# A change to a kernel

A Trainium2 kernel in raw Bass. Each change is traced through the code before it is run; then its result is given, and at the end why.

## The inputs

From the reference program:

~~~python
kernel_name = 'mk_xattn_ffn_d1_seqx_r4_1a51a3'
~~~

The reference program's inputs, by name, type and shape:

~~~text
x: float32 [4, 512, 512]
ctx_2048: float32 [4, 512, 512]
L0_xattn_Wh: float32 [4, 128, 128]
L0_xattn_wg_w: float32 [512, 512]
L0_xattn_wo_w: float32 [512, 512]
L0_xattn_gn_gamma: float32 [512]
L0_xattn_gn_beta: float32 [512]
L0_ffn_Wg: float32 [16, 512]
L0_ffn_W1: float32 [16, 352, 512]
L0_ffn_W3: float32 [16, 352, 512]
L0_ffn_W2: float32 [16, 512, 352]
L0_ffn_Ws1: float32 [704, 512]
L0_ffn_Ws3: float32 [704, 512]
L0_ffn_Ws2: float32 [512, 704]
~~~

## The kernel

This version passes the check below. Parts that the changes do not touch are left out, as marked.

~~~python
from contextlib import ExitStack
import concourse.bass as bass
from concourse import mybir
ALU = mybir.AluOpType
ACT = mybir.ActivationFunctionType
F32 = mybir.dt.float32
F32R = mybir.dt.float32r
BF16 = mybir.dt.bfloat16
I32 = mybir.dt.int32
U32 = mybir.dt.uint32
AX = mybir.AxisListType.X
P = 128
B, S, D = 4, 512, 512
H, HD = 4, 128
KT = D // P
ST = S // P
Q = 32
NQ = P // Q
TOK = B * S
NT = TOK // P
E, G, TOPG, TOPK = 16, 4, 2, 4
EG = E // G
INTER = 352
IC = 3
N_SHARED = 2
XR = 4
XG = 4
GR = 4
NW = E + N_SHARED
W13 = KT * 2 * INTER
WCOL = W13 + IC * D
NR = TOK * TOPK // P + E
NRP = NR + 4
PIECE = WCOL // NT
LN_EPS, GN_EPS = 1e-5, 1e-3
OUT = -1e30
LAG, PACE = 3, 5
C_ID, C_UP, C_ONE = 0, 128, 256
C_IOTA, C_CAP, C_LT, C_LG, C_TILE, C_KDEC = 384, 400, 416, 672, 688, 768
C_EPS = 784
C_ALL = 786
# ... lines 42 to 45 left out
def pipeline(eng, tiles, parts, ramp=2, ring=2, each_pass=None):
# ... lines 47 to 52 left out
        for ahead, fn in parts:
# ... lines 54 to 68 left out
def stream(eng, phases, aheads, ring, ramp=2):
# ... lines 70 to 72 left out
        for i, ahead in enumerate(aheads):
# ... lines 74 to 77 left out
    at = -max(0, most)
    for p, (tiles, looped, fns, each_pass) in enumerate(phases):
# ... lines 80 to 85 left out
        if hi > lo:
# ... lines 87 to 94 left out
            at = hi
# ... lines 96 to 98 left out
def xattn_moe(nc, x, heads, wg, wo, gn, wr, wexp, tables, qdecay, out):
    outer = ExitStack()
    with outer:
        def psum(name, shape, dt):
            return outer.enter_context(nc.psum_tensor(name, shape, dt))
        def sem(name):
            return outer.enter_context(nc.semaphore(name))
        def keep(name, shape, dt):
            return outer.enter_context(nc.sbuf_tensor(name, shape, dt))
        const = keep("const", [P, C_ALL], F32)
        cbf = keep("cbf", [P, 2, P], BF16)
# ... lines 110 to 112 left out
        raw = keep("raw", [P, 2, WCOL], F32)
        logits = keep("logits", [P, NT, E], F32)
        ident = const[:, C_ID:C_ID + P]
        ones = const[:, C_ONE:C_ONE + P]
        with ExitStack() as front:
            wg_hi = front.enter_context(nc.sbuf_tensor("wg_hi", [P, KT, D], F32R))
            wg_lo = front.enter_context(nc.sbuf_tensor("wg_lo", [P, KT, D], F32R))
        with ExitStack() as early:
            def sb1(name, shape, dt):
                return early.enter_context(nc.sbuf_tensor(name, shape, dt))
# ... lines 123 to 125 left out
            at_sb = sb1("at_sb", [P, AT_COL], F32)
            g_sb = sb1("g_sb", [P, HD], F32)
            qdec = sb1("qdec", [P, H, S], F32)
            ctx_sum = sb1("ctx_sum", [P, B], F32)
            gate_out = sb1("gate_out", [P, 2, D], F32)
# ... lines 131 to 136 stand in the diff
            wo_lo = late.enter_context(nc.sbuf_tensor("wo_lo", [P, KT, D], F32R))
        whi = keep("whi", [P, 2, WCOL], F32R)
        wlo = keep("wlo", [P, 2, WCOL], F32R)
        raw_all, whi_all, wlo_all = (w[:, :, :].rearrange("p a n -> p (a n)") for w in (raw, whi, wlo))
        with ExitStack() as front:
            xn_hi = front.enter_context(nc.sbuf_tensor("xn_hi", [P, 2, KT, P], F32R))
            xn_lo = front.enter_context(nc.sbuf_tensor("xn_lo", [P, 2, KT, P], F32R))
        with ExitStack() as mid:
            def sb2(name, shape, dt):
                return mid.enter_context(nc.sbuf_tensor(name, shape, dt))
# ... lines 147 to 158 left out
            sd1 = sb2("sd1", [P, 2, 2], F32)
            st3 = sb2("st3", [P, NT, H, 6], F32)
            mv3 = sb2("mv3", [P, NT, 2], F32)
            sd3 = sb2("sd3", [P, 3, NT], F32)
# ... lines 163 to 196 stand in the diff
        gath = raw[:, :, :].rearrange("p a n -> p (a n)")[:, 0:GR * TOPK * D].rearrange("p (r k n) -> p r k n", r=GR, k=TOPK)
        ps = psum("ps", [P, 8, 512], F32)
        gate_d = nc.dram_tensor("gate_d", [TOK, D], F32, kind="Internal").ap()
        xn_d = nc.dram_tensor("xn_d", [TOK, D], F32, kind="Internal").ap()
        xslot_d = nc.dram_tensor("xslot_d", [NR * P, D], F32, kind="Internal").ap()
# ... lines 202 to 204 left out
        w1_loaded = [sem(f"w1_loaded{c}") for c in range(KT)]
        x_loaded = [sem(f"x_loaded{r}") for r in range(XR)]
        cbf_ready, zero_ready, zeroed = sem("cbf_ready"), sem("zero_ready"), sem("zeroed")
# ... lines 208 to 210 left out
        wg_high, wg_low, warm = sem("wg_high"), sem("wg_low"), sem("warm")
# ... lines 212 to 222 left out
        o_normed, o_gamma, o_beta, gated = (sem(n) for n in ("o_normed", "o_gamma", "o_beta", "gated"))
        a_tr, a_xT, a_lo, a_mm = (sem(n) for n in ("a_tr", "a_xT", "a_lo", "a_mm"))
        wo_high, wo_low = sem("wo_high"), sem("wo_low")
        x1_ready, l_stats, l_aggr, l_std, l_rstd, xn_ready = (sem(n) for n in ("x1_ready", "l_stats", "l_aggr", "l_std", "l_rstd", "xn_ready"))
        b_tr, b_xT, r_mm, r_ready = (sem(n) for n in ("b_tr", "b_xT", "r_mm", "r_ready"))
        xn_stored = [sem(f"xn_stored{r}") for r in range(XR)]
        rt, rt_low, rt_exp, rt_sel, rt_mm, rt_slots, rt_done = (sem(n) for n in ("rt", "rt_low", "rt_exp", "rt_sel", "rt_mm", "rt_slots", "rt_done"))
        raw_loaded = [sem(f"raw_loaded{p}") for p in range(2)]
        first_hi, first_lo, w_hi = (sem(n) for n in ("first_hi", "first_lo", "w_hi"))
        w13_ready, w2_ready = sem("w13_ready"), sem("w2_ready")
# ... lines 233 to 236 left out
        silu, h_ready, h_tr, h_hi, h_lo, h_pad = (sem(n) for n in ("silu", "h_ready", "h_tr", "h_hi", "h_lo", "h_pad"))
# ... lines 238 to 254 left out
        def _(sp):
# ... lines 256 to 279 left out
            def load_gate(t, r, turn):
# ... lines 281 to 283 left out
            def load_x3(t, r, turn):
                if type(t) is not int or t >= 2:
                    sp.wait_ge(x1_ready, t - 1)
                sp.dma_start(xin[:, r % 2, :], rows(x, r * ST + turn)).then_inc(x3_loaded[r % 2], 16)
            def store_xn(t, r, turn):
                sp.wait_ge(xn_ready, t + 1)
                sp.dma_start(rows(xn_d, t), xr[:, r, :]).then_inc(xn_stored[r], 16)
            def load_tile(base, src):
                def fn(t, r, turn):
                    sp.wait_ge(x_tr, base + t + 1)
                    blocks = rows(src, t).rearrange("(c i) (q n) -> i q c n", i=Q, q=NQ)
                    for q in range(NQ):
                        sp.dma_start(xg[q * Q:(q + 1) * Q, r, :].rearrange("i (c n) -> i c n", c=NQ),
# ... lines 297 to 308 stand in the diff
            def next_tile(t, r, turn):
                if type(t) is not int or t >= XG:
                    load_tile(0, xn_d)(t, r, turn)
            def store_y(t, r, turn):
                p = r % 2
                sp.wait_ge(y_out, 2 + NT + t + 1)
                sp.dma_start(rows(yslot_d, t), ysb[:, p, :]).then_inc(y_stored[p], 16)
            def store_out(t, r, turn):
                sp.wait_ge(y_out, 2 + NT + NR + t + 1)
                sp.wait_ge(comb, TOPK * (t + 1))
                sp.dma_start(rows(out, r * ST + turn), x1[:, t, :]).then_inc(out_stored[r % 2], 16)
# ... lines 320 to 331 left out
        def _(pool):
# ... lines 333 to 358 left out
            def split(o, p, half, before):
                up, down = slice(0, W13), slice(W13, WCOL)
# ... lines 361 to 366 left out
                pool.tensor_copy(whi[:, p, down], raw[:, p, down]).then_inc(w_hi, 1)
                hold(pool, w_hi, 2 * o - 2)
                pool.tensor_tensor(wlo[:, p, down], raw[:, p, down], whi[:, p, down].bitcast(F32), ALU.subtract).then_inc(w2_ready, 1)
            def next_raw(o, p):
                hold(pool, w13_ready, o + 1)
                hold(pool, w2_ready, o + 1)
                pool.dma_start(raw[:, p, :], wexp[bass.ds(o + 2, 1), :, :].rearrange("a p n -> p (a n)")).then_inc(raw_loaded[p], 16)
            def affine(t, p, half):
                hold(pool, o_normed, t + 1)
                pool.tensor_tensor(o_sb[:, bass.ds(t, 1), :], o_sb[:, bass.ds(t, 1), :], gn_sb[:, 0:1, :], ALU.mult).then_inc(o_gamma, 1)
                hold(pool, o_gamma, t + 1)
# ... lines 378 to 384 stand in the diff
            pool.wait_ge(zeroed, 16 * (NR // 8))
            for t in range(NT):
                if t == XR:
                    pool.wait_ge(rt_slots, 2)
                if t == NT - XR:
                    pool.wait_ge(first_lo, 2 * NT)
                    pool.dma_start(raw[:, 1, :], wexp[3, :, :]).then_inc(raw_loaded[1], 16)
                pool.wait_ge(scat_loaded[t % XR], 16 * (t // XR + 1))
                if t >= 2:
                    pool.wait_ge(scattered[(t - 2) % XR], 16 * TOPK * ((t - 2) // XR + 1))
# ... lines 395 to 420 left out
        def _(act):
# ... lines 422 to 482 left out
            def norm_ahead(t, p, half):
# ... lines 484 to 486 left out
            def first_high(slot):
                def fn(t, p, half):
                    if slot and type(t) is int and t == 0:
                        act.wait_ge(raw_loaded[1], 16)
                    act.activation(whi[:, slot, bass.ds(t * PIECE, PIECE)], raw[:, slot, bass.ds(t * PIECE, PIECE)], ACT.Copy).then_inc(first_hi, 1)
                return fn
            def evac_a(t, p, half):
# ... lines 494 to 497 left out
            def evac_b(t, p, half):
                act.wait_ge(b_tr, t + 1)
                if type(t) is not int or t >= 2:
                    act.wait_ge(r_mm, t - 1)
                act.activation(xT2[:, p, :, :], ps[:, 4 + p, :], ACT.Copy).then_inc(b_xT, 1)
# ... lines 503 to 513 stand in the diff
                return fn
            def x_high(base):
                def fn(t, p, half):
                    act.wait_ge(x_tr, XG + base + t + 1)
# ... lines 518 to 523 stand in the diff
                    act.wait_ge(mm2, base + t)
                    act.activation(hhi[:, :], ps[:, 4, 0:IC * P], ACT.Copy).then_inc(h_hi, 1)
                return fn
            def y_evac(t, p, half):
                act.wait_ge(mm2, NT + t + 1)
# ... lines 529 to 535 stand in the diff
            def exponents(t, p, half):
                if type(t) is int and t == 5:
# ... lines 538 to 544 stand in the diff
        def _(pe):
            pe.sem_inc(s1_tr, XR)
            pe.sem_inc(s1_mm, 2)
            pe.sem_inc(mm1, 2)
            pe.wait_ge(c_loaded, 16)
            def transposes(dst, src, n, done):
                for k in range(n):
                    mm = pe.transpose(dst[:, k * P:(k + 1) * P], src[:, k * P:(k + 1) * P], ident)
                mm.then_inc(done, 1)
# ... lines 554 to 560 left out
            def gate_1(t, r, turn):
# ... lines 562 to 564 left out
                for k in range(KT):
# ... lines 566 to 569 left out
                    mm = pe.matmul(ps[:, 2 + p, :], xn_lo[:, p, k, :], wg_hi[:, k, :], start=False, stop=(k == KT - 1))
# ... lines 571 to 626 left out
            def tr_a(t, r, turn):
# ... lines 628 to 632 left out
            def proj(t, r, turn):
# ... lines 634 to 639 left out
                for k in range(KT):
                    pe.matmul(ps[:, 2 + p, :], xT[:, p, k, :], wo_hi[:, k, :], start=(k == 0), stop=False)
                    pe.matmul(ps[:, 2 + p, :], xT[:, p, k, :], wo_lo[:, k, :], start=False, stop=False)
                    mm = pe.matmul(ps[:, 2 + p, :], xT_lo[:, p, k, :], wo_hi[:, k, :], start=False, stop=(k == KT - 1))
                mm.then_inc(a_mm, 1)
            def tr_b(t, r, turn):
                p = r % 2
                pe.wait_ge(xn_ready, t + 1)
                if type(t) is not int or t >= 2:
                    pe.wait_ge(b_xT, t - 1)
                transposes(ps[:, 4 + p, :], xr[:, r, :], KT, b_tr)
            def router(t, r, turn):
                p = r % 2
                pe.wait_ge(b_xT, t + 1)
                if type(t) is not int or t >= 2:
                    pe.wait_ge(r_ready, t - 1)
                elif t == 0:
                    pe.wait_ge(o_ready, ST * H)
# ... lines 658 to 674 stand in the diff
                    a, need = which(t, 2 + r)
                    pe.wait_ge(x_lo, base + t + 1)
                    pe.wait_ge(h_ready, base + t)
                    if base == NT and type(t) is int and t == NR - 1:
                        pe.sem_inc(mm1, 1)
# ... lines 680 to 685 stand in the diff
                            wh, wl = whi[:, a, c:c + INTER], wlo[:, a, c:c + INTER]
                            pe.matmul(ps[:, 2 + m, 0:INTER], xh, wh, start=(k == 0), stop=False)
                            pe.matmul(ps[:, 2 + m, 0:INTER], xh, wl, start=False, stop=False)
# ... lines 689 to 694 stand in the diff
                    a, need = which(t, (r + 2) % XG)
                    pe.wait_ge(h_lo, base + t + 1)
                    if base == NT and type(t) is int and t == NR - 1:
                        pe.wait_ge(y_out, base + t + 1)
                        pe.sem_inc(mm2, 1)
                        return
                    pe.wait_ge(w2_ready, need)
                    pe.wait_ge(y_out, base + t + 1)
                    for k in range(IC):
# ... lines 704 to 708 left out
                        mm = pe.matmul(ps[:, 5 + p, :], hl, wh, start=False, stop=(k == IC - 1))
                    mm.then_inc(mm2, 1)
                return fn
            def tr_h(base):
                def fn(t, p, half):
                    if base == 0 and type(t) is int and t == 0:
                        pe.wait_ge(h_pad, 1)
                    pe.wait_ge(h_ready, base + t + 1)
                    pe.wait_ge(h_lo, base + t)
                    transposes(ps[:, 4, :], hx[:, :], IC, h_tr)
                return fn
            words = []
            def load_words(j):
                words[:] = [pe.value_load(packed[0:1, bass.ds(j + i, 1)], min_val=0, max_val=32 ** XG - 1) for i in range(2)]
            def routed(t, entry):
                if type(t) is int:
                    need = pe.value_load(order[0:1, t:t + 1], min_val=2, max_val=E + 1)
# ... lines 726 to 733 stand in the diff
        @block.vector
        def _(dve):
            def norm_1(t, r, turn):
                p = r % 2
# ... lines 738 to 802 left out
            def rstd_o(i):
                mine = slice(B * i, B * (i + 1))
# ... lines 805 to 827 left out
            def gate_ahead(t, r, turn):
                p, half = r % 2, 2 * turn + r // 2
                if type(t) is not int or t >= 1:
                    gate_o(t, p, half)
            def a_low(t, r, turn):
                p, half = r % 2, 2 * turn + r // 2
# ... lines 834 to 845 stand in the diff
                dve.wait_ge(x3_loaded[p], 16 * (half + 1))
                dve.tensor_tensor(x1[:, bass.ds(t, 1), :], ps[:, 2 + p:3 + p, :], xin[:, p:p + 1, :], ALU.add).then_inc(x1_ready, 1)
                hold(dve, x1_ready, t + 1)
                dve.bn_stats(st1[:, p, :], x1[:, bass.ds(t, 1), :]).then_inc(l_stats, 1)
                hold(dve, l_stats, t + 1)
                dve.bn_aggr(mv1[:, p, :], st1[:, p, :]).then_inc(l_aggr, 1)
            def norm_x2(t, r, turn):
                p, half = r % 2, 2 * turn + r // 2
# ... lines 854 to 858 left out
                if type(t) is not int or t >= XR:
                    dve.wait_ge(xn_stored[r], 16 * turn)
                dve.tensor_scalar(xr[:, r:r + 1, :], x1[:, bass.ds(t, 1), :], mv1[:, p, 0:1], sd1[:, p, 1:2],
                                  ALU.subtract, ALU.mult).then_inc(xn_ready, 1)
            def keep_logits(t, r, turn):
# ... lines 864 to 875 stand in the diff
                ins.then_inc(rt, 1)
                dve.wait_ge(rt, steps[0])
            def h_mult(base):
                def fn(t, p, half):
                    dve.wait_ge(silu, base + t + 1)
                    dve.wait_ge(h_tr, base + t)
                    dve.tensor_tensor(hx[:, 0:INTER], ps[:, 3, 0:INTER], sg[:, :], ALU.mult).then_inc(h_ready, 1)
                return fn
            def x_turn(base):
                def fn(t, r, turn):
                    p = r % 2
                    dve.wait_ge(xg_loaded[r], 16 * NQ * (base // XG + turn + 1))
                    if base or type(t) is not int or t >= 2:
                        dve.wait_ge(x_lo, base + t - 1)
                    dve.transpose(ps[:, p, :], xg[:, r, :].rearrange("p (c k j) -> p k c j", c=NQ, k=KT)).then_inc(x_tr, 1)
                return fn
            def x_low(base):
                def fn(t, r, turn):
                    p = r % 2
                    dve.wait_ge(x_hi, base + t + 1)
                    dve.tensor_tensor(xlo[:, p, :], ps[:, p, :], xhi[:, p, :].bitcast(F32), ALU.subtract).then_inc(x_lo, 1)
                return fn
            def h_low(base):
                def fn(t, p, half):
                    dve.wait_ge(h_hi, base + t + 1)
                    dve.tensor_tensor(hlo[:, :], ps[:, 4, 0:IC * P], hhi[:, :].bitcast(F32), ALU.subtract).then_inc(h_lo, 1)
                return fn
            def add_shared(base):
              def fn(t, r, turn):
                p = r % 2
                dve.wait_ge(mm2, base + t + 1)
                dve.tensor_tensor(x1[:, bass.ds(t, 1), :], x1[:, bass.ds(t, 1), :], ps[:, 5 + p:6 + p, :], ALU.add).then_inc(y_out, 1)
              return fn
            mine = gsc[:, :, :, None].to_broadcast([P, NT, G, G])
            other = gsc[:, :, None, :].to_broadcast([P, NT, G, G])
            beats = gcmp[:, 0, :, :]
# ... lines 912 to 941 stand in the diff
                step(dve.tensor_tensor(tc, ntile[:, 1, :, None].to_broadcast([P, E, E]),
                                       const[:, None, C_CAP:C_CAP + E].to_broadcast([P, E, E]), ALU.is_gt))
                step(dve.tensor_reduce(ntile[:, 0, :], tc, AX, ALU.add))
                step(dve.tensor_tensor(tc, ntile[:, 0, None, :].to_broadcast([P, E, E]),
                                       const[:, C_LT:C_LT + E * E].rearrange("p (a b) -> p a b", a=E), ALU.mult))
# ... lines 947 to 959 stand in the diff
                dve.tensor_tensor(top8f[:, :, 0:TOPK], top8[:, :, 0:TOPK], first.to_broadcast([P, NT, TOPK]), ALU.subtract).then_inc(rt_low, 1)
            def r_weights():
                dve.wait_ge(rt_exp, 2)
                step(dve.tensor_reduce(total[:, 0, :], score[:, :, :], AX, ALU.add))
                step(dve.reciprocal(total[:, 1, :], total[:, 0, :]))
                step(dve.tensor_tensor(top8[:, :, 0:TOPK], top8f[:, :, 0:TOPK], total[:, 1, :, None].to_broadcast([P, NT, TOPK]), ALU.mult))
            def r_tables():
                step(dve.tensor_tensor(ntile[0:1, 0, :], ntile[0:1, 0, :], ntile[0:1, 1, :], ALU.add))
                step(dve.tensor_tensor(ecmp[:, :, :], ntile[0:1, 0, None, :].to_broadcast([1, NR, E]),
                                       const[0:1, C_TILE:C_TILE + NR, None].to_broadcast([1, NR, E]), ALU.is_le))
                step(dve.tensor_reduce(tabf[:, 0:NR], ecmp[:, :, :], AX, ALU.add))
                step(dve.tensor_scalar(tabf[:, 0:NR], tabf[:, 0:NR], float(E - 1), 2.0, ALU.min, ALU.add))
                step(dve.tensor_scalar(tabf[:, NRP:NRP + E], ntile[0:1, 1, :], float(NT), None, ALU.add))
                step(dve.memset(tabf[:, NR:NRP], 0.0))
            def r_packed():
                step(dve.tensor_copy(order[:, :], tabf[:, :]))
                n = NR // XG
                entry = [tabf[:, i:i + XG * (n - 1) + 1:XG] for i in range(2, 2 + XG)]
                step(dve.scalar_tensor_tensor(packf[:, :], entry[3], 32.0, entry[2], ALU.mult, ALU.add))
                step(dve.scalar_tensor_tensor(packf[:, :], packf[:, :], 32.0, entry[1], ALU.mult, ALU.add))
# ... lines 980 to 1012 stand in the diff
                dve.wait_ge(mm2, NT + NR + t + 1)
                if issued["comb"]:
                    dve.wait_ge(comb, issued["comb"])
                dve.tensor_tensor(x1[:, t:t + 1, :], x1[:, t:t + 1, :], ps[:, 5 + p:6 + p, :], ALU.add).then_inc(y_out, 1)
                issued["y_out"] += 1
            def combine(quarter):
                def fn(s, r, turn):
                    begin, end = (max(0, min(TOPK * NT, ((4 * u + v) - 4 * LAG) * PACE // 4)) for u, v in ((s, quarter), (s, quarter + 1)))
                    for n in range(begin, end):
                        t, k = n // TOPK, n % TOPK
                        if k == 0:
                            dve.wait_ge(gathered[t % GR], 16 * TOPK * (t // GR + 1))
                        dve.wait_ge(y_out, issued["y_out"])
                        if n:
                            dve.wait_ge(comb, n)
                        dve.scalar_tensor_tensor(x1[:, t:t + 1, :], gath[:, t % GR, k:k + 1, :], top8[:, t:t + 1, k],
# ... lines 1029 to 1035 stand in the diff
            dve.sem_inc(w2_ready, 1)
            stream(dve, [(NR, True, (x_turn(NT), None, x_low(NT), None, h_mult(NT), None, None, h_low(NT), None), None),
                         (NT, False, (x_turn(NT + NR), combine(0), x_low(NT + NR), combine(1), h_mult(NT + NR), add_last, combine(2),
                                      h_low(NT + NR), combine(3)), None)], (2, 0, 1, 0, 0, -1, 0, 0, 0), XG)
def constants():
# ... lines 1041 to 1072 left out
        up = np.stack([blocked(w1), blocked(w3)], axis=2)
        down = np.zeros((IC * P, D), w2.dtype)
# ... lines 1075 to 1093 left out
~~~

## The check

Each version is built for the chip and then run in the instruction-level simulator with its race detector on. The run must end, and the outputs must be finite and agree with the reference within bounds. A version can fail by a data race, a semaphore race, a deadlock, NaN or inf, wrong values, a read of memory that it has not written, or a refusal by the build. The simulator fills memory that was never written with NaN and refuses most reads of bytes that still belong to an earlier tile. The race detector takes semaphore waits and drains, with what follows from them, as order. Queue order serves between TensorE's matmuls and transposes, except in the row-tile case below; on another engine it does not order a compute instruction's write after an earlier compute instruction's read, whatever the distance. It also counts as data races, when nothing orders them, two engines on one PSUM bank and 32-partition quadrant, reads included; two matmuls from different row tiles of one tiling mode into one bank and quadrant; and two Pool instructions in which different Q7 cores both read or both write the same 16 partitions, the cores being counted from each operand's start partition. A wait on an engine's compute instruction covers its earlier compute instructions. Most reads of SBUF or PSUM bytes last written under another tensor's name are refused, padding included.

## Change 1, to the kernel above

~~~diff
--- before.py
+++ after.py
@@ -131,6 +131,20 @@
             w_sum, v_sum = gate_out[:, 0, :], gate_out[:, 1, :]
             wg_sb = sb1("wg_sb", [P, KT, D], F32)
             xq = sb1("xq", [P, XR, D], F32)
+        with ExitStack() as routing:
+            routing.enter_context(nc.sbuf_tensor("whi_first", [P, WCOL], F32))
+            def sb4(name, shape, dt):
+                return routing.enter_context(nc.sbuf_tensor(name, shape, dt))
+            gsc = sb4("gsc", [P, NT, G], F32)
+            gcmp = sb4("gcmp", [P, 2, NT, G * G], F32)
+            gkeep = sb4("gkeep", [P, NT, G], F32)
+            masked = sb4("masked", [P, NT, E], F32)
+            top8i = sb4("top8i", [P, NT, 8], U32)
+            onehot = sb4("onehot", [P, NT, TOPK * E], F32)
+            sel = sb4("sel", [P, NT * E], BF16)
+            tcmp = sb4("tcmp", [P, E * E], F32)
+            slot = sb4("slot", [P, NT * E], F32)
+            pick = sb4("pick", [P, NT, TOPK * E], F32)
         with ExitStack() as late:
             late.enter_context(nc.sbuf_tensor("heads_keep", [P, KT * D + B * S + 2 * HCOL + AT_COL + HD + H * S + B + 2 * D], F32))
             wo_hi = late.enter_context(nc.sbuf_tensor("wo_hi", [P, KT, D], F32R))
@@ -163,34 +177,24 @@
         def sb3(name, shape, dt):
             return keep(name, shape, dt)
         xg = sb3("xg", [P, XG, D], F32)
+        xhi = sb3("xhi", [P, 2, KT * P], F32R)
+        xlo = sb3("xlo", [P, 2, KT * P], F32R)
+        top8 = sb3("top8", [P, NT, 8], F32)
+        top8f = sb3("top8f", [P, NT, 8], F32)
+        score = sb3("score", [P, NT, E], F32)
         total = sb3("total", [P, 2, NT], F32)
-        score = sb3("score", [P, NT, E], F32)
-        gsc = sb3("gsc", [P, NT, G], F32)
-        gcmp = sb3("gcmp", [P, 2, NT, G * G], F32)
-        gkeep = sb3("gkeep", [P, NT, G], F32)
-        masked = sb3("masked", [P, NT, E], F32)
-        top8 = sb3("top8", [P, NT, 8], F32)
-        top8i = sb3("top8i", [P, NT, 8], U32)
-        top8f = sb3("top8f", [P, NT, 8], F32)
-        onehot = sb3("onehot", [P, NT, TOPK * E], F32)
-        sel = sb3("sel", [P, NT * E], BF16)
-        tcmp = sb3("tcmp", [P, E * E], F32)
+        hx = sb3("hx", [P, IC * P], F32)
+        hhi = sb3("hhi", [P, IC * P], F32R)
+        hlo = sb3("hlo", [P, IC * P], F32R)
+        sg = sb3("sg", [P, INTER], F32)
         ntile = sb3("ntile", [P, 2, E], F32)
-        slot = sb3("slot", [P, NT * E], F32)
-        pick = sb3("pick", [P, NT, TOPK * E], F32)
         slotf = sb3("slotf", [P, NT * TOPK], F32)
         sloti = sb3("sloti", [P, NT * TOPK], I32)
-        ecmp = sb3("ecmp", [1, NR, E], F32)
         tabf = sb3("tabf", [1, NRP + E], F32)
         order = sb3("order", [1, NRP + E], I32)
         packf = sb3("packf", [1, NR // XG], F32)
         packed = sb3("packed", [1, NR // XG], I32)
-        xhi = sb3("xhi", [P, 2, KT * P], F32R)
-        xlo = sb3("xlo", [P, 2, KT * P], F32R)
-        sg = sb3("sg", [P, INTER], F32)
-        hx = sb3("hx", [P, IC * P], F32)
-        hhi = sb3("hhi", [P, IC * P], F32R)
-        hlo = sb3("hlo", [P, IC * P], F32R)
+        ecmp = sb3("ecmp", [1, NR, E], F32)
         ysb = sb3("ysb", [P, 2, D], F32)
         scat = sb3("scat", [P, XR, D], F32)
         wo_sb = raw[:, 1, 0:KT * D].rearrange("p (k n) -> p k n", k=KT)
@@ -297,12 +301,12 @@
                                      blocks[:, q, :, :]).then_inc(xg_loaded[r], 16)
                 return fn
             def first_tiles(t, p, half):
-                if type(t) is int and t == NT - 2:
+                if t == 8:
                     sp.wait_ge(gated, XG)
                     for r in range(XG):
                         sp.wait_ge(xn_stored[r], 16)
                         load_tile(0, xn_d)(r, r, 0)
-            pipeline(sp, NT, [(2, load_gate), (-2, store_xn), (1, load_x3), (0, first_tiles)], ring=B)
+            pipeline(sp, NT, [(2, load_gate), (-2, store_xn), (1, load_x3), (0, first_tiles)], ramp=NT, ring=B)
             for r in range(XR):
                 sp.wait_ge(xn_stored[r], 16 * (NT // XR))
             sp.wait_ge(r_ready, NT)
@@ -378,7 +382,24 @@
                 pool.tensor_tensor(o_sb[:, bass.ds(t, 1), :], o_sb[:, bass.ds(t, 1), :], gn_sb[:, 1:2, :], ALU.add).then_inc(o_beta, 1)
             pool.wait_ge(wo_low, KT)
             pool.dma_start(raw[:, 1, :], wexp[1, :, :]).then_inc(raw_loaded[1], 16)
-            pipeline(pool, NT, [(0, affine)], ramp=0)
+            def first_low(t):
+                pool.wait_ge(first_hi, t + 1)
+                at = slice(t * PIECE, (t + 1) * PIECE)
+                pool.tensor_tensor(wlo[:, 0, at], raw[:, 0, at], whi[:, 0, at].bitcast(F32), ALU.subtract).then_inc(first_lo, 1)
+            for t in range(0, NT):
+                affine(t, t % 2, t // 2)
+                if t >= XR:
+                    first_low(t - XR)
+            for t in range(NT - XR, NT):
+                first_low(t)
+            pool.wait_ge(first_lo, -(-W13 // PIECE))
+            pool.sem_inc(w13_ready, 1)
+            pool.wait_ge(first_lo, NT)
+            pool.sem_inc(w2_ready, 1)
+            pool.wait_ge(gated, NT)
+            pool.memset(hx[:, :], 0.0).then_inc(h_pad, 1)
+            for r in range(XR):
+                pool.wait_ge(xn_stored[r], 16 * (NT // XR))
             pool.wait_ge(first_lo, NT)
             pool.dma_start(raw[:, 0, :], wexp[2, :, :]).then_inc(raw_loaded[0], 16)
             pool.wait_ge(rt_slots, 1)
@@ -503,11 +524,8 @@
             def std_3(t, p, half):
                 act.wait_ge(l_aggr, t + 1)
                 act.activation(sd1[:, p, 0:1], mv1[:, p, 1:2], ACT.Sqrt, bias=const[:, C_EPS:C_EPS + 1]).then_inc(l_std, 1)
-            pipeline(act, NT, [(1, evac_a), (4, norm_ahead), (0, std_3), (-2, evac_b), (0, first_high(0))])
             def silu_g(base):
                 def fn(t, p, half):
-                    if base == 0 and type(t) is int and t == 0:
-                        act.wait_ge(h_pad, 1)
                     act.wait_ge(mm1, 2 + base + t + 1)
                     act.wait_ge(h_ready, base + t)
                     act.activation(sg[:, :], ps[:, 2, 0:INTER], ACT.Silu).then_inc(silu, 1)
@@ -518,6 +536,20 @@
                     act.wait_ge(mm1, base + t + 1)
                     act.activation(xhi[:, p, :], ps[:, p, :], ACT.Copy).then_inc(x_hi, 1)
                 return fn
+            def evac_b_on(t, p, half):
+                if type(t) is not int or t < NT - 2:
+                    evac_b(t, p, half)
+            def early(t, p, half):
+                if type(t) is int and t == NT - 3:
+                    x_high(0)(0, 0, 0)
+                if type(t) is int and t == NT - 1:
+                    x_high(0)(1, 1, 0)
+                    act.activation(sg[:, 0:1], const[:, C_EPS:C_EPS + 1], ACT.Silu).then_inc(warm, 1)
+            pipeline(act, NT, [(1, evac_a), (4, norm_ahead), (0, std_3), (-2, evac_b_on), (0, first_high(0)), (0, early)])
+            act.wait_ge(warm, 2)
+            silu_g(0)(0, 0, 0)
+            evac_b(NT - 2, 0, NT // 2 - 1)
+            evac_b(NT - 1, 1, NT // 2 - 1)
             def h_high(base):
                 def fn(t, p, half):
                     act.wait_ge(h_tr, base + t + 1)
@@ -529,7 +561,15 @@
                 if type(t) is not int or t >= 2:
                     act.wait_ge(y_stored[p], 16 * half)
                 act.activation(ysb[:, p, :], ps[:, 5 + p, :], ACT.Copy).then_inc(y_out, 1)
+            def x_high_on(t, p, half):
+                if type(t) is not int or t >= 2:
+                    x_high(0)(t, p, half)
+            def silu_on(t, p, half):
+                if type(t) is not int or t >= 1:
+                    silu_g(0)(t, p, half)
             def second_high(t, p, half):
+                if type(t) is int and t == 4:
+                    act.wait_ge(rt_slots, 2)
                 for i in (2 * t - 8, 2 * t - 7) if type(t) is int else ():
                     if 0 <= i < NT:
                         first_high(1)(i, p, half)
@@ -538,7 +578,7 @@
                     act.wait_ge(rt_low, 1)
                     act.activation(score[:, :, :], score[:, :, :], ACT.Exp).then_inc(rt_exp, 1)
                     act.activation(top8f[:, :, 0:TOPK], top8f[:, :, 0:TOPK], ACT.Exp).then_inc(rt_exp, 1)
-            pipeline(act, NT, [(1, x_high(0)), (0, silu_g(0)), (0, h_high(0)), (0, second_high), (0, exponents)], ramp=12)
+            pipeline(act, NT, [(1, x_high_on), (0, silu_on), (0, h_high(0)), (0, second_high), (0, exponents)], ramp=12)
             stream(act, [(NR, True, (x_high(NT), silu_g(NT), y_evac, h_high(NT)), None),
                          (NT, True, (x_high(NT + NR), silu_g(NT + NR), None, h_high(NT + NR)), None)], (1, 0, -1, 0), 2)
         @block.tensor
@@ -658,17 +698,6 @@
                 for k in range(KT):
                     mm = pe.matmul(ps[:, 6 + p, 0:E], xT2[:, p, k, :], wr_sb[:, k, :], start=(k == 0), stop=(k == KT - 1))
                 mm.then_inc(r_mm, 1)
-            pipeline(pe, NT, [(1, tr_a), (0, proj), (-2, tr_b), (-3, router)], ring=XR)
-            def route(t, r, turn):
-                if type(t) is not int or t != 1:
-                    return
-                pe.wait_ge(rt_sel, 1)
-                pe.wait_ge(cbf_ready, 1)
-                pe.matmul(ps[:, 7, 0:NT * E], cbf[:, 0, :], sel[:, :], start=True, stop=False, skip_group_check=True)
-                for d in range(1, NT + 1):
-                    mm = pe.matmul(ps[:, 7, d * E:(NT + 1) * E], cbf[:, 1, :], sel[:, 0:(NT + 1 - d) * E], start=False, stop=(d == NT),
-                                   skip_group_check=True)
-                mm.then_inc(rt_mm, 1)
             def up(base, which):
                 def fn(t, r, turn):
                     p = r % 2
@@ -680,6 +709,8 @@
                         return
                     pe.wait_ge(w13_ready, need)
                     for m in range(2):
+                        if base == 0 and type(t) is int and t == 0:
+                            pe.wait_ge(x1_ready, NT - 1 + m)
                         for k in range(KT):
                             c = (2 * k + m) * INTER
                             xh, xl = xhi[:, p, k * P:(k + 1) * P], xlo[:, p, k * P:(k + 1) * P]
@@ -689,6 +720,30 @@
                             mm = pe.matmul(ps[:, 2 + m, 0:INTER], xl, wh, start=False, stop=(k == KT - 1))
                     mm.then_inc(mm1, 1)
                 return fn
+            def first(t, place):
+                return 0, 1
+            def tr_b_on(t, r, turn):
+                if type(t) is not int or t < NT - 2:
+                    tr_b(t, r, turn)
+            def router_on(t, r, turn):
+                if type(t) is not int or t < NT - 3:
+                    router(t, r, turn)
+            pipeline(pe, NT, [(1, tr_a), (0, proj), (-2, tr_b_on), (-3, router_on)], ring=XR)
+            up(0, first)(0, 0, 0)
+            for t in range(NT - 2, NT):
+                tr_b(t, t % XR, t // XR)
+            for t in range(NT - 3, NT):
+                router(t, t % XR, t // XR)
+            def route(t, r, turn):
+                if type(t) is not int or t != 1:
+                    return
+                pe.wait_ge(rt_sel, NT // XR)
+                pe.wait_ge(cbf_ready, 1)
+                pe.matmul(ps[:, 7, 0:NT * E], cbf[:, 0, :], sel[:, :], start=True, stop=False, skip_group_check=True)
+                for d in range(1, NT + 1):
+                    mm = pe.matmul(ps[:, 7, d * E:(NT + 1) * E], cbf[:, 1, :], sel[:, 0:(NT + 1 - d) * E], start=False, stop=(d == NT),
+                                   skip_group_check=True)
+                mm.then_inc(rt_mm, 1)
             def down(base, which):
                 def fn(t, r, turn):
                     p = r % 2
@@ -726,8 +781,12 @@
                 else:
                     need = words[entry // XG] // 32 ** (entry % XG) % 32
                 return bass.ds((need + 1) % 2, 1), need
-            first, last = (lambda t, place: (0, 1)), (lambda t, place: (1, NW))
-            pipeline(pe, NT, [(0, route), (-1, down(0, first)), (0, tr_h(0)), (1, up(0, first))], ring=XG)
+            def last(t, place):
+                return 1, NW
+            def up_on(t, r, turn):
+                if type(t) is not int or t:
+                    up(0, first)(t, r, turn)
+            pipeline(pe, NT, [(-1, down(0, first)), (0, tr_h(0)), (0, route), (1, up_on)], ring=XG)
             pe.wait_ge(rt_done, 1)
             stream(pe, [(NR, True, (down(NT, routed), tr_h(NT), up(NT, routed)), load_words),
                         (NT, True, (down(NT + NR, last), tr_h(NT + NR), up(NT + NR, last)), None)], (-1, 0, 1), XG)
@@ -834,12 +893,10 @@
                 dve.wait_ge(a_xT, t + 1)
                 dve.tensor_tensor(xT_lo[:, p, :, :], ps[:, p, :].rearrange("p (k n) -> p k n", k=KT), xT[:, p, :, :].bitcast(F32),
                                   ALU.subtract).then_inc(a_lo, 1)
-            def first_low(slot):
-                def fn(t, r, turn):
-                    dve.wait_ge(first_hi, NT * slot + t + 1)
-                    at = bass.ds(t * PIECE, PIECE)
-                    dve.tensor_tensor(wlo[:, slot, at], raw[:, slot, at], whi[:, slot, at].bitcast(F32), ALU.subtract).then_inc(first_lo, 1)
-                return fn
+            def second_low(t):
+                dve.wait_ge(first_hi, NT + t + 1)
+                at = slice(t * PIECE, (t + 1) * PIECE)
+                dve.tensor_tensor(wlo[:, 1, at], raw[:, 1, at], whi[:, 1, at].bitcast(F32), ALU.subtract).then_inc(first_lo, 1)
             def norm_x1(t, r, turn):
                 p, half = r % 2, 2 * turn + r // 2
                 dve.wait_ge(a_mm, t + 1)
@@ -864,12 +921,6 @@
                 p, half = r % 2, 2 * turn + r // 2
                 dve.wait_ge(r_mm, t + 1)
                 dve.tensor_copy(logits[:, bass.ds(t, 1), :], ps[:, 6 + p:7 + p, 0:E]).then_inc(r_ready, 1)
-            def first_set(t, r, turn):
-                first_low(0)(t, r, turn)
-                if type(t) is int and t == NT - 1:
-                    dve.wait_ge(first_lo, NT)
-                    dve.sem_inc(w13_ready, 1)
-                    dve.sem_inc(w2_ready, 1)
             steps = [0]
             def step(ins):
                 steps[0] += 1
@@ -912,30 +963,36 @@
             ties = gcmp[:, 1, :, :]
             hot = onehot[:, :, :].rearrange("p t (k e) -> p t k e", k=TOPK)
             tc = tcmp[:, :].rearrange("p (a b) -> p a b", a=E)
-            def r_groups():
-                step(dve.tensor_reduce(gsc[:, :, :], logits[:, :, :].rearrange("p t (g e) -> p (t g) e", g=G), AX, ALU.max))
-                dve.tensor_tensor(beats.rearrange("p t (g o) -> p t g o", g=G), other, mine, ALU.is_gt)
-                step(dve.tensor_tensor(ties.rearrange("p t (g o) -> p t g o", g=G), other, mine, ALU.is_equal))
-                step(dve.tensor_tensor(ties, ties, const[:, None, C_LG:C_LG + G * G].to_broadcast([P, NT, G * G]), ALU.mult))
-                step(dve.tensor_tensor(beats, beats, ties, ALU.add))
-                step(dve.tensor_reduce(gkeep[:, :, :], beats.rearrange("p t (g o) -> p (t g) o", g=G), AX, ALU.add))
-                step(dve.tensor_scalar(gkeep[:, :, :], gkeep[:, :, :], TOPG - 0.5, OUT, ALU.is_gt, ALU.mult))
-                step(dve.tensor_tensor(masked[:, :, :].rearrange("p t (g e) -> p (t g) e", g=G),
-                                       logits[:, :, :].rearrange("p t (g e) -> p (t g) e", g=G),
-                                       gkeep[:, :, :].rearrange("p t g -> p (t g)")[:, :, None].to_broadcast([P, NT * G, EG]), ALU.add))
-                for t in range(NT):
+            def of(q):
+                return slice(XR * q, XR * (q + 1))
+            def flat(t, q):
+                return t[:, of(q), :].rearrange("p t g -> p (t g)")
+            def grouped(t, q):
+                return t[:, of(q), :].rearrange("p t (g e) -> p (t g) e", g=G)
+            def r_beaten(q):
+                dve.wait_ge(r_ready, XR * (q + 1))
+                step(dve.tensor_reduce(flat(gsc, q), grouped(logits, q), AX, ALU.max))
+                dve.tensor_tensor(beats[:, of(q), :].rearrange("p t (g o) -> p t g o", g=G), other[:, of(q), :, :], mine[:, of(q), :, :], ALU.is_gt)
+                step(dve.tensor_tensor(ties[:, of(q), :].rearrange("p t (g o) -> p t g o", g=G), other[:, of(q), :, :], mine[:, of(q), :, :], ALU.is_equal))
+                step(dve.tensor_tensor(ties[:, of(q), :], ties[:, of(q), :], const[:, None, C_LG:C_LG + G * G].to_broadcast([P, XR, G * G]), ALU.mult))
+                step(dve.tensor_tensor(beats[:, of(q), :], beats[:, of(q), :], ties[:, of(q), :], ALU.add))
+            def r_groups(q):
+                step(dve.tensor_reduce(flat(gkeep, q), grouped(beats, q), AX, ALU.add))
+                step(dve.tensor_scalar(gkeep[:, of(q), :], gkeep[:, of(q), :], TOPG - 0.5, OUT, ALU.is_gt, ALU.mult))
+                step(dve.tensor_tensor(grouped(masked, q), grouped(logits, q), flat(gkeep, q)[:, :, None].to_broadcast([P, XR * G, EG]), ALU.add))
+                for t in range(XR * q, XR * (q + 1)):
                     last = dve.max(top8[:, t, :], masked[:, t, :])
                 step(last)
-            def r_indices():
-                for t in range(NT):
+            def r_indices(q):
+                for t in range(XR * q, XR * (q + 1)):
                     last = dve.max_index(top8i[:, t, :], top8[:, t, :], masked[:, t, :])
                 step(last)
-            def r_experts():
-                step(dve.tensor_copy(top8f[:, :, 0:TOPK], top8i[:, :, 0:TOPK]))
-                step(dve.tensor_tensor(hot, top8f[:, :, 0:TOPK, None].to_broadcast([P, NT, TOPK, E]),
-                                       const[:, None, None, C_IOTA:C_IOTA + E].to_broadcast([P, NT, TOPK, E]), ALU.is_equal))
-                step(dve.tensor_reduce(score[:, :, :], onehot[:, :, :].rearrange("p t (k e) -> p t e k", k=TOPK), AX, ALU.add))
-                dve.tensor_copy(sel[:, :], score[:, :, :].rearrange("p t e -> p (t e)")).then_inc(rt_sel, 1)
+                step(dve.tensor_copy(top8f[:, of(q), 0:TOPK], top8i[:, of(q), 0:TOPK]))
+            def r_experts(q):
+                step(dve.tensor_tensor(hot[:, of(q), :, :], top8f[:, of(q), 0:TOPK, None].to_broadcast([P, XR, TOPK, E]),
+                                       const[:, None, None, C_IOTA:C_IOTA + E].to_broadcast([P, XR, TOPK, E]), ALU.is_equal))
+                step(dve.tensor_reduce(score[:, of(q), :], onehot[:, of(q), :].rearrange("p t (k e) -> p t e k", k=TOPK), AX, ALU.add))
+                dve.tensor_copy(sel[:, XR * E * q:XR * E * (q + 1)], flat(score, q)).then_inc(rt_sel, 1)
             def r_places():
                 dve.wait_ge(rt_mm, 1)
                 step(dve.tensor_copy(ntile[:, 1, :], ps[:, 7, NT * E:(NT + 1) * E]))
@@ -947,13 +1004,12 @@
                 step(dve.tensor_reduce(ntile[:, 1, :], tc, AX, ALU.add))
                 step(dve.scalar_tensor_tensor(slot[:, :].rearrange("p (t e) -> p t e", t=NT), ntile[:, 1, None, :].to_broadcast([P, NT, E]),
                                               float(P), ps[:, 7, 0:NT * E].rearrange("p (t e) -> p t e", t=NT), ALU.mult, ALU.add))
-            def r_slots():
-                for part, (a, b) in enumerate(((0, XR), (XR, NT))):
-                    step(dve.tensor_tensor(pick[:, a:b, :].rearrange("p t (k e) -> p t k e", k=TOPK), hot[:, a:b, :, :],
-                                           slot[:, a * E:b * E].rearrange("p (t e) -> p t e", e=E)[:, :, None, :].to_broadcast([P, b - a, TOPK, E]),
-                                           ALU.mult))
-                    step(dve.tensor_reduce(slotf[:, a * TOPK:b * TOPK], pick[:, a:b, :].rearrange("p t (k e) -> p (t k) e", k=TOPK), AX, ALU.add))
-                    dve.tensor_copy(sloti[:, a * TOPK:b * TOPK], slotf[:, a * TOPK:b * TOPK]).then_inc(rt_slots, 1)
+            def r_slots(a, b):
+                step(dve.tensor_tensor(pick[:, a:b, :].rearrange("p t (k e) -> p t k e", k=TOPK), hot[:, a:b, :, :],
+                                       slot[:, a * E:b * E].rearrange("p (t e) -> p t e", e=E)[:, :, None, :].to_broadcast([P, b - a, TOPK, E]),
+                                       ALU.mult))
+                step(dve.tensor_reduce(slotf[:, a * TOPK:b * TOPK], pick[:, a:b, :].rearrange("p t (k e) -> p (t k) e", k=TOPK), AX, ALU.add))
+                dve.tensor_copy(sloti[:, a * TOPK:b * TOPK], slotf[:, a * TOPK:b * TOPK]).then_inc(rt_slots, 1)
             def r_shifted():
                 first = top8[:, :, 0:1]
                 step(dve.tensor_tensor(score[:, :, :], logits[:, :, :], first.to_broadcast([P, NT, E]), ALU.subtract))
@@ -980,33 +1036,69 @@
                 step(dve.scalar_tensor_tensor(packf[:, :], packf[:, :], 32.0, entry[0], ALU.mult, ALU.add))
                 dve.tensor_copy(packed[:, :], packf[:, :]).then_inc(rt_done, 1)
             def route_1(t, r, turn):
-                if type(t) is int and t == 0:
-                    r_indices()
+                if type(t) is int and t == 2:
+                    r_places()
+                    r_slots(0, XR)
             def route_2(t, r, turn):
-                if type(t) is int and t < 7:
-                    for part in ((r_experts,), (r_places, r_slots), (), (r_tables,), (r_packed,), (r_shifted,), (r_weights,))[t]:
-                        part()
+                if type(t) is not int or not 1 <= t < 7:
+                    return
+                if t == 1:
+                    r_experts(ST - 1)
+                    x_turn(0)(3, 3, 0)
+                if t == 2:
+                    r_slots(XR, NT)
+                if t == 3:
+                    r_tables()
+                if t == 4:
+                    r_packed()
+                if t == 5:
+                    r_shifted()
+                if t == 6:
+                    r_weights()
             def second_set(t, r, turn):
                 for i in (2 * t - 8, 2 * t - 7) if type(t) is int else ():
                     if 0 <= i < NT:
-                        first_low(1)(i, r, turn)
+                        second_low(i)
             def x_turn_on(t, r, turn):
-                if type(t) is not int or t >= 2:
+                if type(t) is not int or t >= XG:
                     x_turn(0)(t, r, turn)
             def x_low_on(t, r, turn):
+                if type(t) is not int or t >= 2:
+                    x_low(0)(t, r, turn)
+            def h_mult_on(t, p, half):
                 if type(t) is not int or t >= 1:
-                    x_low(0)(t, r, turn)
-            def ahead(t, r, turn):
-                if type(t) is int and t == NT - 1:
-                    x_turn(0)(0, 0, 0)
-                    x_turn(0)(1, 1, 0)
-                    x_low(0)(0, 0, 0)
-            pipeline(dve, NT, [(2, gate_ahead), (1, a_low), (0, norm_x1), (-1, norm_x2), (-1, first_set), (-2, ahead), (-3, keep_logits)], ring=XR)
-            dve.wait_ge(r_ready, NT)
-            r_groups()
-            for r in range(XR):
-                dve.wait_ge(xn_stored[r], 16 * (NT // XR))
-            dve.memset(hx[:, :], 0.0).then_inc(h_pad, 1)
+                    h_mult(0)(t, p, half)
+            def h_low_on(t, p, half):
+                if type(t) is not int or t >= 1:
+                    h_low(0)(t, p, half)
+            def between(t, r, turn):
+                s = t + 3
+                if s in (7, 11, 15):
+                    if s == 15:
+                        x_turn(0)(1, 1, 0)
+                    r_beaten(s // XR - 1)
+                if s in (8, 12, 16):
+                    r_groups(s // XR - 2)
+                if s in (9, 13):
+                    if s == 13:
+                        x_turn(0)(0, 0, 0)
+                    r_indices(s // XR - 2)
+                if s in (10, 14):
+                    if s == 14:
+                        x_low(0)(0, 0, 0)
+                    r_experts(s // XR - 2)
+                if s == 16:
+                    x_low(0)(1, 1, 0)
+                    r_indices(2)
+                    dve.wait_ge(h_pad, 1)
+                    h_mult(0)(0, 0, 0)
+                    r_experts(2)
+            pipeline(dve, NT, [(2, gate_ahead), (1, a_low), (0, norm_x1), (-1, norm_x2), (-3, between), (-3, keep_logits)], ramp=NT, ring=XR)
+            r_beaten(ST - 1)
+            h_low(0)(0, 0, 0)
+            r_groups(ST - 1)
+            x_turn(0)(2, 2, 0)
+            r_indices(ST - 1)
             issued = {"comb": 0, "y_out": 2 + NT + NR}
             def add_last(t, r, turn):
                 p = r % 2
@@ -1029,7 +1121,7 @@
                                                  x1[:, t:t + 1, :], ALU.mult, ALU.add).then_inc(comb, 1)
                         issued["comb"] += 1
                 return fn
-            pipeline(dve, NT, [(2, x_turn_on), (1, x_low_on), (0, route_1), (0, h_mult(0)), (0, route_2), (-1, add_shared(0)), (0, h_low(0)),
+            pipeline(dve, NT, [(2, x_turn_on), (1, x_low_on), (0, route_1), (0, h_mult_on), (0, route_2), (-1, add_shared(0)), (0, h_low_on),
                                (0, second_set)], ramp=11, ring=XG)
             dve.wait_ge(first_lo, 2 * NT)
             dve.sem_inc(w13_ready, 1)
~~~

### Trace

1. The hunks, in order.
   - New stack `routing`: `whi_first` [P, WCOL], then gsc, gcmp, gkeep, masked, top8i, onehot, sel, tcmp, slot, pick. It sits at the base that `early`, `late` and then `whi` use.
   - `sb3` list reordered without those ten tensors. It lies on the bytes of `mid`.
   - SP: `first_tiles` at t == 8, `ramp=NT`.
   - Pool: affine unrolled, slot-0 `first_low`, sem_inc of w13_ready and w2_ready, memset of hx, waits on xn_stored.
   - ACT: `early`, a Silu warm-up into sg, silu 0, evac_b 14 and 15 after the pipeline, a wait on rt_slots 2.
   - PE: `up(0)(0)` moved before tr_b 14, 15 and router 13 to 15; route waits rt_sel 4 and runs after tr_h.
   - DVE: routing by quarters of 4 tiles, in `between`, after it and in route_1/route_2; x_turn 0 to 2, x_low 0 and 1, h_mult 0, h_low 0 issued early; x_turn 3 in route_2.

2. Sizes of the routing overlay. WCOL = 2816 + 1536 = 4352 words. The ten tensors take 64+512+64+256+128+1024+128+256+256+1024 = 3712 words, so they span 4352 to 8064, inside `whi` slot 1 (4352 to 8704). Slot-0 writes by `first_high(0)` touch only `whi_first`, and `wlo` begins at 8704.

3. Does `first_high(1)` overwrite live routing data? ACT waits `rt_slots, 2` at t == 4. The increment follows the second `r_slots`, whose reads of hot, slot and pick are behind `step` waits. sel is read by PE, and `r_places` waits rt_mm. Later `r_tables`, `r_shifted` and `r_weights` use ntile, score, top8, top8f and total, which are in `sb3`. Slot 1 is wholly rewritten in 16 pieces of 272 before PE needs it. Closed.

4. Does routing write over attention data still read? The first write is at s = 7. By then DVE has kept logits 0 to 3, behind r_mm, and router 0 waited `o_ready, ST * H`. Attention is finished.

5. The `sb3` overlay. The first line of `mid` is left out, but `sp.wait_ge(gated, XG)` before filling xg (2048 words) is consistent with o_sb, 512 words a tile, standing first. On that layout xhi is tiles 4-5, xlo 6-7, top8/top8f/score exactly tile 8, total and hx (4640 to 5023) tile 9, hhi 9-10, hlo 10-11, sg (to 6143) tile 11. Is top8 written at s = 8 before tile 8 is consumed? In iteration 8 `norm_x1(8)` runs first and waits a_mm 9, which follows tr_a(8). No. hx: Pool waits gated 16, issued in DVE iteration 13, after norm_x1(12) waited a_mm 13; tile 9 is done. The other early buffers are in lower tiles. ysb and scat come late, after all logits.

6. Pool `first_low`. At t = 4 it handles piece 0 behind first_hi 1, which ACT issues after evac_a(1), behind DVE gating and PE. So earlier readers of the bytes under wlo are covered. Deadlock? affine(t) needs ACT iteration t-4, and first_low(t-4) needs that same iteration, which needs only gated tiles up to t-2. No cycle. w13_ready: ceil(2816/272) = 11 pieces cover W13. w2_ready follows all 16. The reload of raw slot 0 follows first_lo 16.
   Could DVE's later first_lo increments meet Pool's waits? DVE passes h_pad only after Pool has seen 16. No.

7. PSUM at s = 13: `x_turn(0)(0)` writes bank 0, last read by DVE `a_low(14)` in the same iteration. Queue order does not serve here. Between them `norm_x1(13)` does `hold(dve, x1_ready, t + 1)`, a wait on a later DVE instruction, which covers a_low(14). ACT's read is behind a_xT. At s = 15 bank 1 was last read by a_low(15) in iteration 14. Both closed. x_turn 2 and 3 wait x_lo 1 and 2.

8. Early chain, with values. DVE s = 13 gives x_tr 5. ACT iteration 13 `x_high(0)(0)` needs x_tr 5 and mm1 1 (preset 2). DVE s = 14 x_low needs x_hi 1. DVE s = 15 gives x_tr 6, and ACT iteration 15 gives x_hi 2. These ACT iterations are unrolled, since norm_ahead four ahead ends any loop by 12. xg loads are issued at SP iteration 8, when tiles 0 to 3 are already queued for storing.

9. Tail, suspicion of a cycle. PE `up(0)(0)` needs x_lo 1, w13_ready 1, x1_ready 15 then 16; banks 2 and 3 are then read out. DVE iteration 16: norm_x2(15), x_low(1), h_pad, then h_mult(0) needs silu 1. ACT skips evac_b 14, 15 and runs silu 0 on mm1 3. It returns to evac_b afterwards. PE tr_b 14 and 15 need b_xT 13 and 14, both given by ACT iteration 15. Router 13 needs b_xT 14 and r_ready 12; DVE keep_logits(13) follows h_mult(0). Router 15 needs r_ready 14, from iteration 16. No cycle. `warm` is waited to 2; its earlier increment is in left-out lines, so it stays a residual risk.

10. Quarters: r_beaten 0,1,2 at s = 7,11,15 needs r_ready 4,8,12; keep_logits 3,7,11 ran in iterations 6,10,14. Groups are at 8,12,16; indices 9,13,16; experts 10,14,16. Quarter 3 runs after the pipeline, its experts in route_2 at t = 1. All four sel parts precede rt_sel 4. The slices keep [P,4,...] shapes, at most three free dims.

11. Next pipeline. PE iteration 0: tr_h(0) writes bank 4, last read by evac_b(14), covered by b_xT 15. up(1) needs h_ready 1. ACT h_high(0) gives h_hi, then DVE h_low(0). DVE iteration 1: x_low(2) needs x_hi 3, from x_tr 7, issued before. h_mult(1), then r_experts(3) and x_turn(3). PE iteration 1: tr_h(1), then route on rt_sel 4, after h_ready 2; route writes bank 7, whose last logits were read before rt_sel. DVE iteration 2: x_low(3) needs x_hi 4, from x_tr 8; then r_places needs rt_mm 1. ACT's rt_slots wait at t = 4 is later than DVE iteration 2. Skipped indices match those issued: x_turn 0-3, x_low 0-1, h_mult 0, h_low 0, up 0, x_high 0-1, silu 0. Down(0)(0) writes bank 5 after b_xT 16.

12. hx padding: the Pool memset precedes h_mult via h_pad, and PE waits h_pad in tr_h. Silu no longer waits h_pad, but it writes only sg, ordered by warm. `t == 8` needs integer t, which `ramp=NT` should give; the pipeline body is left out.

13. Weighing: no fault found. The riskiest new access is `x_turn(0)(0)` into bank 0 at s = 13, closed by the hold on x1_ready in norm_x1(13); next is top8 on tile 8 of o_sb, closed by a_mm 9. Residual doubt lies in the unseen `mid` layout, `warm` and pipeline bodies. The forecast is that the version passes.

Verdict before the run: it passes the check (chance of passing: 83 in 100).

### Result

The version passed the check. It also gave the right result on a Trainium2 chip.

## Why change 1 passed

A near version failed with a data race:

~~~text
RaceCondition: Single-core race (core 0)
READ(logits) without proper synchronization with prior op WRITE(logits) which is DVE instruction #440, but this READ is only synchronized with DVE instructions through #439.
Prior Instruction I-6273 : DVE TensorCopy wait:S[r_mm]>=15 out=[dt.float32@logits_set+224:[[256, 128], [1, 16]]] in=[dt.float32@ps_set+3072:[[4096, 128], [1, 16]]]  update:S[r_ready]++1
Current Instruction I-6276 : DVE TensorReduce out=[dt.float32@gsc_set+48:[[64, 128], [1, 16]]] in=[dt.float32@logits_set+192:[[256, 128], [4, 16], [1, 4]]] op=AluOpType.max axis=AxisListType.X  update:S[rt]++1
~~~

From that version to this one:

~~~diff
--- before.py
+++ after.py
@@ -971,4 +971,5 @@
                 return t[:, of(q), :].rearrange("p t (g e) -> p (t g) e", g=G)
             def r_beaten(q):
+                dve.wait_ge(r_ready, XR * (q + 1))
                 step(dve.tensor_reduce(flat(gsc, q), grouped(logits, q), AX, ALU.max))
                 dve.tensor_tensor(beats[:, of(q), :].rearrange("p t (g o) -> p t g o", g=G), other[:, of(q), :, :], mine[:, of(q), :, :], ALU.is_gt)
~~~

The easiest place to break is the last quarter. After the pipeline, `r_beaten(ST - 1)` reads logits tiles 12 to 15 just behind `keep_logits` 14 and 15 on the same engine. What keeps it right is `dve.wait_ge(r_ready, XR * (q + 1))`, 16 for q = 3. It replaces the removed `dve.wait_ge(r_ready, NT)`.

The near version lacks only that line. Its message pairs I-6273, which writes `logits_set+224` (tile 14, `S[r_mm]>=15`), with I-6276, which reads 64 columns from +192, tiles 12 to 15. The read is synchronized through #439 and the write is #440.

Tile 13 is covered even there: `router` 15 waits r_ready 14, and `keep_logits` 15 waits its r_mm. Nothing covers 14 or 15. Quarters 0 to 2 end at tiles kept one iteration earlier, and the `hold(dve, x1_ready, t + 1)` of the next `norm_x1` covers them.

The deciding rule, that a Vector instruction reading what an earlier one wrote needs a wait or an explicit drain, comes from the message and the check's description. The Trainium skill's Vector engine page agrees: the DRAIN does not make such a read safe.

The trace in hindsight. The forecast was right. Steps 7 and 10 carry it, but step 10 closes the logits reads only in part. It lists "r_ready 4,8,12" and relies on iterations in which `keep_logits` ran. It never gives quarter 3 its value, 16, nor names the same-engine read after write that the near version hit. Step 13 ranks `x_turn(0)(0)` as riskiest instead.

The recount gives 3712 words and an end at 8064 in step 2, tiles 8 to 11 in step 5, and 11 pieces in step 6.

Step 5 rested on the left-out `mid` layout, step 9 on the left-out first increment of `warm`, and step 12 on the left-out pipeline body. The pass settles these doubts for this version.

To carry over. When one whole-tensor pass behind a single wait is split into quarters on the Vector engine, check for each quarter which wait covers its newest producer. The quarter run after the loop loses the holds that the loop's other work supplied.
